# A change to a kernel

A Trainium2 kernel in raw Bass. Each change is traced through the code before it is run; then its result is given, and at the end why.

## The inputs

From the reference program:

~~~python
kernel_name = 'mk_macaron_d1_jaxref_r8_c119d0'
~~~

The reference program's inputs, by name, type and shape:

~~~text
L0_attn_hidden_states: float32 [4, 512, 256]
L0_attn_wq_a: float32 [256, 64]
L0_attn_q_a_norm_w: float32 [64]
L0_attn_wq_b: float32 [64, 2048]
L0_attn_wkv_a: float32 [256, 128]
L0_attn_kv_a_norm_w: float32 [64]
L0_attn_wkv_b: float32 [64, 2048]
L0_attn_wo: float32 [1024, 256]
L0_ffn_gate_kernel: float32 [256, 8]
L0_ffn_w0_kernel: float32 [8, 256, 512]
L0_ffn_w1_kernel: float32 [8, 256, 512]
L0_ffn_wo_kernel: float32 [8, 512, 256]
~~~

## The kernel

This version passes the check below. Parts that the changes do not touch are left out, as marked.

~~~python
import math
from contextlib import ExitStack, contextmanager
import numpy as np
import concourse.bass as bass
from concourse import mybir
F32 = mybir.dt.float32
F32R = mybir.dt.float32r
I32 = mybir.dt.int32
U32 = mybir.dt.uint32
ALU = mybir.AluOpType
ACT = mybir.ActivationFunctionType
AX = mybir.AxisListType
P = 128
B, S, D = 4, 512, 256
T = B * S
NT = T // P
GT = S // P
NG = NT // GT
KC = D // P
E, TOPK, MLP = 8, 2, 512
MC = MLP // P
REGION = T + P
TILES = (T * TOPK + E * (P - 1)) // P
SPARE = TILES - T * TOPK // P
ROW = D + 2
SKIP = 1 << 20
WEXP = 2 * KC * MLP + MC * D
WPIECE = WEXP // 3
NH, HD, ROPE = 16, 64, 64
HALF = ROPE // 2
PAIRS = NH // 2
SCALE = (HD + ROPE) ** -0.5
NPAIR = B * PAIRS
LN_EPS, RMS_EPS = 1e-5, 1e-6
F32_SHARED = 13 * S + P
F32R_SHARED = 4 * GT * 3 * HD + 8 * S + 2 * GT * 2 * P + 2 * 3 * P
def rope_tables():
# ... lines 38 to 46 left out
    ang = np.outer(np.arange(S, dtype=np.float64), freq)
    m = (0.1 * mscale * math.log(factor) + 1.0) / 1.0
    return (np.cos(ang) * m).astype(np.float32), (np.sin(ang) * m).astype(np.float32)
C_ID, C_UP, C_ONE = 0, P, 2 * P
# ... lines 51 to 58 left out
C_SIN = C_COS + S
C_ALL = C_SIN + S
# ... lines 61 to 93 left out
def build(nc, x_in, wq_a, qn_w, wq_b, wkv_a, kvn_w, wkv_b, wo, gate, w0, w1, wout, const, ids_in, out):
    xs = nc.dram_tensor("rows_by_expert", [E * REGION + SPARE * P, ROW], F32, kind="Internal").ap()
    xd = nc.dram_tensor("x_after_moe", [T, D], F32, kind="Internal").ap()
    invd = nc.dram_tensor("inverse_sums", [NPAIR, 2 * S], F32, kind="Internal").ap()
    atd = nc.dram_tensor("attended_transposed", [B * PAIRS * P, S], F32, kind="Internal").ap()
    ctx = ExitStack()
    with ctx:
# ... lines 101 to 106 left out
        bank = [ctx.enter_context(nc.psum_tensor(f"bank{k}", [P, 512], F32)) for k in range(8)]
        wraw = sb("expert_weights", [P, 2, WEXP])
        whi = sb("expert_weights_high", [P, 2 * WEXP], F32R)
        wlo = sb("expert_weights_low", [P, 2 * WEXP], F32R)
        parts = sb("split_rows_and_inner", [P, 2 * (3 * D + MLP)], F32R)
        cst = sb("constants", [P, C_ALL])
        ids = sb("token_ids", [P, NT], I32)
        gate_sb = sb("gate_weights", [P, KC, E])
        wproj = sb("attention_in_weights", [P, KC, 3 * HD])
        norm_w = sb("latent_norm_weights", [P, 2])
        rows = [sb(f"rows{u}", [P, GT, TOPK, ROW]) for u in range(2)]
        wpair = sb("query_weights", [P, PAIRS, 3, P])
        wvo = sb("value_out_weights", [P, PAIRS, D])
# ... lines 120 to 134 left out
        def area(at, shape, parts=P):
            n = int(np.prod(shape))
            v = shared[0:parts, at:at + n]
            names = "abcd"[:len(shape)]
            return v.rearrange(f"p ({' '.join(names)}) -> p {' '.join(names)}", **dict(zip(names, shape)))
# ... lines 140 to 143 left out
        ident, upper, ones = (cst[:, c:c + P] for c in (C_ID, C_UP, C_ONE))
# ... lines 145 to 157 left out
        topf = tiny([GT, TOPK])
# ... lines 159 to 168 left out
        slotf = tiny([TOPK, GT])
        slot = [tiny([TOPK, GT], U32) for _ in range(2)]
# ... lines 171 to 192 left out
        xgroup = [area(u * GT * D, [GT, D]) for u in range(2)]
        xall = area(0, [NT, D])
        o = NT * D
        stage_q = area(o, [NH * 2 * HD])
        stage_kv = area(o + 2048, [NH * 2 * HD], HD)
        stage_o = area(o + 4096, [NH, D], HD)
        qnT = area(o + 8192, [NH, HD], HD)
        knT = area(o + 9216, [NH, HD], HD)
        vT = area(o + 10240, [NH, HD], HD)
        o = 2 * GT * D
        ge_tab = area(o, [TILES, E])
        o = 2 * GT * D
        xslot = [area(o + k * ROW, [ROW]) for k in range(3)]
        o += 3 * ROW + 2
        gated = area(o, [MLP])
        inter = area(o + MLP, [MLP])
        ysb = [area(o + 2 * MLP + k * D, [D]) for k in range(3)]
        o = 2 * GT * D
        kEh, kOh, cq = (split_area(whi, k * B * S, [B, S]) for k in range(3))
        kEl, kOl = (split_area(wlo, k * B * S, [B, S]) for k in range(2))
        vh, vl = (split_area(wlo, 2 * B * S + k * B * GT * HD, [B, GT, HD]) for k in range(2))
        m = F32_SHARED
        xnT = area(m, [KC, S])
        proj = area(m + 1024, [GT, 3 * HD])
        psq = area(m + 1792, [GT, 3 * HD])
        keys = area(m + 2560, [GT, 3 * HD])
        cqn = area(m + 3328, [GT, P])
        rt = [area(m + 3840 + k * GT * HALF, [GT, HALF]) for k in range(4)]
        prob = [area(k * S, [S]) for k in range(2)]
        ropeA, ropeB, rope = (area((2 + k) * S, [S]) for k in range(3))
        raw, rawl, inv, att = ([area((5 + 2 * n + k) * S, [S]) for k in range(2)] for n in range(4))
        invT = area(13 * S, [P], 8)
        vcur = [split_area(split, par * 2 * GT * 3 * HD, [2, GT, 3 * HD]) for par in range(2)]
        o = 4 * GT * 3 * HD
        qh, ql = ([[split_area(split, o + (4 * k + 2 * par + hh) * S, [S]) for hh in range(2)] for par in range(2)]
                  for k in range(2))
        o += 8 * S
        pTh = [split_area(split, o + k * GT * 2 * P, [GT, 2 * P]) for k in range(2)]
        pTl = [split_area(parts, k * GT * 2 * P, [GT, 2 * P]) for k in range(2)]
        o += 2 * GT * 2 * P
# ... lines 233 to 242 stand in the diff
        own_v, own_a, own_p = sem("own_v"), sem("own_a"), sem("own_p")
        veps_ready, rstd_ready = sems("veps_ready", 3), sems("rstd_ready", 3)
        xn_ready, xn_psum = sems("xn_ready", 3), sems("xn_psum", 3)
        xn_sb0, xn_sb1 = sems("xn_sb_a", 3), sems("xn_sb_b", 3)
        xn_copied = sems("xn_copied", 2)
        logits_psum, diff_ready, e2_ready = sems("logits_psum", 2), sems("diff_ready", 2), sems("e2_ready", 2)
        mask_ready, ranks_psum = sems("mask_ready", 2), sems("ranks_psum", 2)
        slots_ready = sems("slots_ready", 2)
        scattered = [sems(f"scattered{f}_", 2) for f in range(2)]
        carry_ready, counts_psum, tables_ready, tails_zeroed = sems("carry_ready", 2), sems("counts_psum", 2), sems("tables_ready", 2), sems("tails_zeroed", 2)
        slots_in = [sems(f"slots_in{f}_", 3) for f in range(2)]
        w_in, whi_ready, wlo_ready = sems("expert_in", 2), sems("expert_high", 2), sems("expert_low", 2)
# ... lines 255 to 265 left out
        proj_psum, proj_sb, var2_ready, rms_ready = sem("proj_psum"), sem("proj_sb"), sem("var2_ready"), sem("rms_ready")
# ... lines 267 to 275 left out
        o_psum, raw_sb, rawl_sb, raw_added = sem("o_psum"), sem("raw_sb"), sem("raw_low_sb"), sem("raw_added")
        pinv_ready, invT_psum, invT_sb, inv_stored = sem("pinv_ready"), sem("invT_psum"), sem("invT_sb"), sem("inv_stored")
        inv_in = sems("inv_in", 2)
        att_ready, att_stored = sem("att_ready"), sems("att_stored", 2)
        attl_in = sems("attl_in", 2)
        wo_psum, x2_ready, out_stored = sem("wo_psum"), sem("x2_ready"), sems("out_stored", 2)
        block = ctx.enter_context(nc.Block())
        def expert_steps(eng, step):
# ... lines 284 to 286 left out
            with eng.Fori(1, TILES // 3 - 1) as i:
# ... lines 288 to 291 left out
        def head_pairs(eng, pair):
            for p in range(4):
                pair(p, p % 2)
            with eng.Fori(0, (NPAIR - 6) // 2) as i:
                for v in range(2):
                    pair(i * 2 + 4 + v, v)
            for p in (NPAIR - 2, NPAIR - 1):
# ... lines 299 to 306 left out
        def _(sp):
# ... lines 308 to 310 left out
            for g in range(NG):
                sp.dma_start(xall[:, g * GT:(g + 1) * GT, :],
                             x_in[g].rearrange("(t p) d -> p t d", p=P)).then_inc(x_in_sem[g], 16)
# ... lines 314 to 321 left out
            def load_expert(f, e):
                to = wraw[:, bass.ds(e % 2, 1), :].rearrange("p a n -> p (a n)")
                for at, w, chunks, n in ((0, w0, KC, MLP), (KC * MLP, w1, KC, MLP), (2 * KC * MLP, wout, MC, D)):
                    sp.dma_start(to[:, at:at + chunks * n].rearrange("p (c n) -> p c n", c=chunks),
                                 w[bass.ds(e, 1)].rearrange("a (c p) n -> p (a c) n", p=P)).then_inc(w_in[f], 16)
            load_expert(0, 0)
            load_expert(0, 1)
            sp.dma_start(xd, x_in.rearrange("b s d -> (b s) d")).then_inc(xd_copied, 16)
# ... lines 330 to 333 left out
            def moe(f):
                sp.wait_ge(tables_ready[f], 1)
                for e in range(E):
                    n = sp.value_load(cnt_i[0:1, e:e + 1], min_val=0, max_val=T)
                    sp.dma_start(xs[bass.ds(n + e * REGION, P), :], zrow[:, :]).then_inc(tails_zeroed[f], 16)
                sp.wait_ge(tails_zeroed[f], 16 * (E if f else E + SPARE))
                for u in range(2):
                    sp.wait_ge(scattered[f][u], 16 * GT * TOPK * NG // 2)
                sp.wait_ge(wlo_ready[f], 3)
                sp.wait_ge(w_in[f], 2 * 48)
                load_expert(f, 2)
                def load_rows(t, v, again):
                    at = sp.value_load(row_tab[0:1, bass.ds(t, 1)], min_val=0, max_val=E * REGION + (SPARE - 1) * P)
                    if again:
                        sp.wait_ge(tag_sb[f], t - 2)
                    sp.dma_start(xslot[v], xs[bass.ds(at, P), :]).then_inc(slots_in[f][v], 16)
                load_rows(0, 0, False)
                load_rows(1, 1, False)
                def step(i, k):
# ... lines 353 to 357 left out
                    e = sp.value_load(load_tab[0:1, bass.ds(t, 1)], min_val=0, max_val=E - 2)
                    with sp.If(e > 0):
                        sp.wait_ge(wlo_ready[f], e * 3)
# ... lines 361 to 366 left out
            for i in range(NG // 2):
                for u in range(2):
                    sp.wait_ge(xn_ready[1], i * 2)
                    sp.dma_start(xgroup[u], xd[bass.ds((i * 2 + u) * S, S), :]
                                 .rearrange("(t p) d -> p t d", p=P)).then_inc(x_in_sem[u], 16)
            def store(p, par, ready):
                at = sp.snap(p * P) if not isinstance(p, int) else p * P
                sp.wait_ge(att_ready, ready)
                sp.dma_start(atd[bass.ds(at, P), :], att[par]).then_inc(att_stored[par], 16)
            def spread(p, par):
                at = p if isinstance(p, int) else sp.snap(p)
                sp.wait_ge(invT_sb, p + 1)
                sp.dma_start(invd[bass.ds(at, 1), :].rearrange("a (k q) -> (a k) q", k=8), invT).then_inc(inv_stored, 16)
                sp.wait_ge(inv_stored, (p + 1) * 16)
                for hh in range(2):
# ... lines 382 to 411 stand in the diff
            own = Steps(pool, own_p)
            nc.gpsimd.memset(zrow[:, 0:D + 1], 0.0).then_inc(zrow_ready, 1)
            nc.gpsimd.memset(zrow[:, D + 1:ROW].bitcast(I32), SKIP).then_inc(zrow_ready, 1)
            def root(n, at, count):
                nc.gpsimd.tensor_tensor(rstd[:, bass.ds(at, count)], veps[:, bass.ds(at, count)],
                                        minus_half[:, 0:count], ALU.pow).then_inc(rstd_ready[n], 1)
            def scatter(f, i, u):
                pool.wait_ge(slots_ready[f], i * 2 + u + 1)
                pool.wait_ge(xn_copied[f], i * 2 + u + 1)
                for k in range(TOPK):
                    for j in range(GT):
                        nc.gpsimd.indirect_dma_start(
                            out=xs, out_offset=bass.IndirectOffsetOnAxis(ap=slot[u][:, k, j:j + 1], axis=0),
                            in_=rows[u][:, j, k, :], in_offset=None).then_inc(scattered[f][u], 16)
            def add_results(f, dst):
                def turn(i):
                    for v in range(3):
                        pool.wait_ge(y_sb[f], i * 3 + v + 1)
                        prev = (v - 1) % 3
                        pool.wait_ge(added[f][prev], (i + (v > 0)) * 16)
                        pool.sem_inc(add_due[f], 1)
                        nc.gpsimd.indirect_dma_start(
                            out=dst, out_offset=bass.IndirectOffsetOnAxis(
                                ap=tag[v][:, 1:2].bitcast(U32), axis=0),
                            in_=ysb[v], in_offset=None, bounds_check=T - 1, oob_is_err=False,
                            compute_op=ALU.add).then_inc(added[f][v], 16)
                turn(0)
                with pool.Fori(1, TILES // 3) as i:
                    turn(i)
            pool.wait_ge(const_in, 48)
            pool.wait_ge(veps_ready[0], 1)
            root(0, 0, NT)
            for i in range(NG // 2):
# ... lines 445 to 447 left out
            add_results(0, xd)
            for g in range(NG):
                pool.wait_ge(veps_ready[1], g + 1)
# ... lines 451 to 459 left out
            def load_weights(p, used):
                a = p % PAIRS if isinstance(p, int) else pool.snap(p % PAIRS)
                src = wpair[:, bass.ds(a, 1), :, :].rearrange("p a s n -> p (a s) n")
# ... lines 463 to 468 left out
            def load_values(p, par, used):
                if used is not None:
                    pool.wait_ge(o_psum, used)
                high, low = (src[:, bass.ds(p // PAIRS, 1), :, :] for src in (vh, vl))
# ... lines 473 to 475 left out
            def rope_sum(p, last_used):
# ... lines 477 to 479 left out
                nc.gpsimd.tensor_tensor(rope, ropeA, ropeB, ALU.add).then_inc(rope_ready, 1)
# ... lines 481 to 489 left out
            def add_lower(p, par):
                pool.wait_ge(raw_sb, p * 2 + 2)
                pool.wait_ge(rawl_sb, p * 2 + 2)
                nc.gpsimd.tensor_tensor(raw[par], raw[par], rawl[par], ALU.add).then_inc(raw_added, 1)
            def multiply(p, par, fills, stored):
                if stored is not None:
                    pool.wait_ge(att_stored[par], stored)
# ... lines 497 to 513 left out
            def pair(p, par, half):
                last = among(p, NPAIR - 1)
# ... lines 516 to 519 left out
                if not among(p, NPAIR - 2, NPAIR - 1):
# ... lines 521 to 529 left out
            with pool.Fori(0, (NPAIR - 6) // 2) as i:
                for v in range(2):
                    pair(i * 2 + 4 + v, v, i + 2)
            for p in (NPAIR - 2, NPAIR - 1):
                pair(p, p % 2, p // 2)
            multiply(NPAIR - 2, 0, NPAIR // 2, (NPAIR // 2 - 1) * 16)
            add_lower(NPAIR - 1, 1)
            multiply(NPAIR - 1, 1, NPAIR // 2, (NPAIR // 2 - 1) * 16)
            for i in range(NG // 2):
                for u in range(2):
                    g = i * 2 + u
                    pool.wait_ge(veps_ready[2], g + 1)
                    root(2, 0, GT)
                    scatter(1, i, u)
            for u in range(2):
                pool.wait_ge(out_stored[u], 16 * NG // 2)
            add_results(1, out.rearrange("b s d -> (b s) d"))
            for v in range(3):
                pool.wait_ge(added[1][v], 16 * TILES // 3)
# ... lines 549 to 569 stand in the diff
            own.settle()
            nc.scalar.mul(stage_q, stage_q, SCALE).then_inc(scaled_w, 1)
            for k, dst in enumerate((qnT, qnT, knT, knT, vT, vT)):
                act.wait_ge(fold_psum, k + 1)
                nc.scalar.copy(dst[:, (k % 2) * 8:(k % 2) * 8 + 8, :].rearrange("p h n -> p (h n)"),
                               bank[k][0:HD, :]).then_inc(wt_sb, 1)
            for k in range(2):
                act.wait_ge(fold_psum, 6 + k + 1)
                src = bank[6 + k][:, :].rearrange("p (a h n) -> p a h n", a=4, h=2)
                for hh in range(2):
                    last = nc.scalar.copy(wpair[:, 4 * k:4 * k + 4, 2, (1 - hh) * HD:(2 - hh) * HD], src[:, :, hh, :])
                last.then_inc(folded_w, 1)
            for k in range(4):
                act.wait_ge(fold_psum, 8 + k + 1)
                nc.scalar.copy(wvo[:, 2 * k:2 * k + 2, :].rearrange("p a n -> p (a n)"), bank[k][:, :]).then_inc(folded_w, 1)
            def split_high(f, e, piece):
                par = e % 2
                nc.scalar.copy(whi[:, bass.ds(par * WEXP + piece * WPIECE, WPIECE)],
                               wraw[:, bass.ds(par, 1), piece * WPIECE:(piece + 1) * WPIECE]
                               .rearrange("p a n -> p (a n)")).then_inc(whi_ready[f], 1)
            def moe(f):
                def xt_high(t, v):
                    act.wait_ge(xt_psum[f], t + 1)
                    nc.scalar.copy(xTh[:, v, :, :].rearrange("p c n -> p (c n)"), bank[0][:, 0:D]).then_inc(xth_sb[f], 1)
                def it_high(t):
                    act.wait_ge(it_psum[f], t + 1)
                    nc.scalar.copy(interTh[:, :, :].rearrange("p c n -> p (c n)"), bank[6][:, :]).then_inc(ith_sb[f], 1)
                def step(i, k):
# ... lines 598 to 600 left out
                    else:
                        e = act.value_load(split_tab[0:1, bass.ds(t, 1)], min_val=0, max_val=E - 1)
# ... lines 603 to 618 left out
                        split_high(f, e, piece)
                act.wait_ge(tables_ready[f], 1)
                expert_steps(act, step)
                it_high(TILES - 1)
            moe(0)
# ... lines 624 to 630 stand in the diff
                    act.wait_ge(kT_psum, g + 1)
                    nc.scalar.copy(kEh[:, g, :], bank[4][:, :]).then_inc(k_high, 1)
                    nc.scalar.copy(kOh[:, g, :], bank[5][:, :]).then_inc(k_high, 1)
                    nc.scalar.copy(cq[:, g, :], bank[6][:, :]).then_inc(k_high, 1)
            def exp(s, k, par, first):
# ... lines 636 to 641 left out
            def high_probs(p, k, first):
                act.wait_ge(pT_psum, p * 8 + k + 1)
                if k % 2 == 0 and not (first and k < 4):
                    act.wait_ge(o_psum, p * 4 + k // 2 - 1)
                nc.scalar.copy(pTh[k // 2 % 2][:, :, (k % 2) * P:(k % 2 + 1) * P],
                               bank[4 + k % 2][:, :].rearrange("p (c n) -> p c n", c=GT)).then_inc(pT_high, 1)
            def queries_latent(p, par, hh):
                act.wait_ge(qz_psum, p + 1)
                rows_ = (slice(HD, P), slice(0, HD))[hh]
                nc.scalar.copy(qh[par][hh][rows_], bank[7][rows_, :]).then_inc(qz_high, 1)
            def queries_rope(p, par, hh):
                act.wait_ge(rope_ready, p + 1)
                rows_ = (slice(0, HD), slice(HD, P))[hh]
                nc.scalar.copy(qh[par][hh][rows_], rope[rows_]).then_inc(rope_high, 1)
            def take_output(p, par, hh):
                rows_ = slice(hh * HD, (hh + 1) * HD)
                act.wait_ge(o_psum, p * 4 + hh * 2 + 2)
                if hh == 0 and not among(p, 0, 1):
                    act.wait_ge(att_ready, p - 1)
                nc.scalar.copy(raw[par][rows_], bank[6][rows_, :]).then_inc(raw_sb, 1)
            def take_inverse(p):
                act.wait_ge(invT_psum, p + 1)
                act.wait_ge(inv_stored, p * 16)
                nc.scalar.copy(invT, bank[7][0:8, 0:P]).then_inc(invT_sb, 1)
            def pair(p, par):
                first, last = among(p, 0), among(p, NPAIR - 1)
# ... lines 668 to 682 left out
            for hh in range(2):
                queries_latent(0, 0, hh)
            for hh in range(2):
                queries_rope(0, 0, hh)
            exp(0, 0, 0, True)
# ... lines 688 to 697 stand in the diff
            own = Steps(dve, own_v)
            V = nc.vector
            def ln_stats(x, at, tiles, signal):
                for j in range(tiles):
                    own.step(V.bn_stats(stats[:, j, :], x[:, j, :]))
                own.settle()
                for j in range(tiles):
                    own.step(V.bn_aggr(mv[:, bass.ds(at + j, 1), :].rearrange("p a b -> p (a b)"), stats[:, j, :]))
                own.settle()
                ins = V.tensor_scalar(veps[:, bass.ds(at, tiles)],
                                      mv[:, bass.ds(at, tiles), 1:2].rearrange("p a b -> p (a b)"),
                                      LN_EPS, None, ALU.add)
                if signal is None:
                    own.step(ins)
                else:
                    ins.then_inc(signal, 1)
            def ln_rows(n, x, at, g, u):
                for j in range(GT):
                    ins = V.tensor_scalar(rows[u][:, j, 0, 0:D], x[:, j, :],
# ... lines 717 to 729 stand in the diff
                for j in range(GT):
                    own.step(V.max(top[:, j, :], logit[:, j, :]))
                own.settle()
                for j in range(GT):
                    own.step(V.max_index(topi[:, j, :], top[:, j, :], logit[:, j, :]))
                own.settle()
                own.step(V.tensor_copy(topf, topi[:, :, 0:TOPK]))
# ... lines 737 to 742 left out
                V.tensor_tensor(mask, hot1, hot2, ALU.add).then_inc(mask_ready[f], 1)
                dve.wait_ge(e2_ready[f], g + 1)
                own.step(V.tensor_scalar(den, e2, 1.0, None, ALU.add))
                own.settle()
                own.step(V.reciprocal(rden, den))
                own.settle()
                V.tensor_scalar(rows[u][:, :, 0, D:D + 1], rden.unsqueeze(2), 0.5, None, ALU.mult)
                V.scalar_tensor_tensor(rows[u][:, :, 1, D:D + 1], e2.unsqueeze(2), 0.5, rden.unsqueeze(2),
                                       ALU.mult, ALU.mult)
# ... lines 752 to 757 stand in the diff
                                         region_at.unsqueeze(1).to_broadcast([P, GT, E]), ALU.add))
                own.settle()
                V.tensor_tensor(carry, carry, msum, ALU.add).then_inc(carry_ready[f], 1)
                own.step(V.tensor_tensor(pl1, place, hot1, ALU.mult))
                own.step(V.tensor_tensor(pl2, place, hot2, ALU.mult))
                own.settle()
                own.step(V.tensor_reduce(slotf[:, 0, :], pl1, AX.X, ALU.add))
                own.step(V.tensor_reduce(slotf[:, 1, :], pl2, AX.X, ALU.add))
                own.settle()
                V.tensor_copy(slot[u], slotf).then_inc(slots_ready[f], 1)
            def tables(f):
# ... lines 769 to 775 left out
                own.step(V.tensor_reduce(ntile, over, AX.X, ALU.add))
# ... lines 777 to 779 left out
                own.step(V.tensor_tensor_scan(tend, ntile, zero8, 0.0, ALU.add, ALU.add))
# ... lines 781 to 784 left out
                own.step(V.tensor_reduce(texp, ge_tab, AX.X, ALU.add))
# ... lines 786 to 788 left out
                own.step(V.tensor_reduce(tfirst, ge_tab, AX.X, ALU.add))
# ... lines 790 to 793 left out
                own.step(V.scalar_tensor_tensor(trow, tfirst, float(P), trow, ALU.mult, ALU.add))
# ... lines 795 to 800 left out
                for ahead, tab in ((1, split_tab), (2, load_tab)):
# ... lines 802 to 805 left out
                    own.step(V.tensor_scalar(trow, texp, 1.0, None, ALU.add))
# ... lines 807 to 812 left out
            def split_low(f, e, piece):
                par = e % 2
                dve.wait_ge(whi_ready[f], e * 3 + piece + 1)
                V.tensor_tensor(wlo[:, bass.ds(par * WEXP + piece * WPIECE, WPIECE)],
                                wraw[:, bass.ds(par, 1), piece * WPIECE:(piece + 1) * WPIECE].rearrange("p a n -> p (a n)"),
                                whi[:, bass.ds(par * WEXP + piece * WPIECE, WPIECE)].bitcast(F32),
                                ALU.subtract).then_inc(wlo_ready[f], 1)
            def moe(f):
                def xt_low(t, v):
                    dve.wait_ge(xth_sb[f], t + 1)
                    V.tensor_tensor(xTl[:, v, :, :].rearrange("p c n -> p (c n)"), bank[0][:, 0:D],
# ... lines 824 to 832 left out
                def keep_tag(t, i, k):
                    dve.wait_ge(added[f][k % 3], (i + k // 3) * 16)
                    V.tensor_copy(tag[k % 3].bitcast(I32), xslot[k % 3][:, D:ROW].bitcast(I32)).then_inc(tag_sb[f], 1)
                def scale(t, v):
                    dve.wait_ge(y_psum[f], t + 1)
                    dve.wait_ge(tag_sb[f], t + 1)
                    V.tensor_scalar(ysb[v], bank[7][:, 0:D], tag[v][:, 0:1], None, ALU.mult).then_inc(y_sb[f], 1)
                def step(i, k):
# ... lines 841 to 843 left out
                    else:
                        e = dve.value_load(split_tab[0:1, bass.ds(t, 1)], min_val=0, max_val=E - 1)
# ... lines 846 to 865 left out
            own.step(V.memset(carry, 0.0))
            own.step(V.memset(zero8, 0.0))
            dve.wait_ge(const_in, 48)
            for g in range(NG):
# ... lines 870 to 878 stand in the diff
            for two in range(2):
                src = q_rope_w[:, :, :, HD + two:2 * HD:2]
                for hh in range(2):
                    at = hh * HD
# ... lines 883 to 887 left out
            for i in range(NG // 2):
                if True:
                    for u in range(2):
                        g = i * 2 + u
                        dve.wait_ge(x_in_sem[u], (i + 2) * 16)
                        ln_stats(xgroup[u], 0, GT, veps_ready[1])
                        dve.wait_ge(rstd_ready[1], g + 1)
                        ln_rows(1, xgroup[u], 0, g, u)
                        dve.wait_ge(xn_psum[1], g * 2 + 2)
                        V.tensor_copy(xnT[:, 1, :], bank[1][:, :]).then_inc(xn_sb1[1], 1)
                        dve.wait_ge(proj_psum, g + 1)
# ... lines 899 to 903 left out
                        own.step(V.tensor_reduce(ssq, psq.rearrange("p t (a n) -> p t a n", a=3), AX.X, ALU.add))
                        own.settle()
                        V.tensor_scalar(rvar, ssq, 1.0 / HD, RMS_EPS, ALU.mult, ALU.add).then_inc(var2_ready, 1)
# ... lines 907 to 913 left out
                        for at in (0, 2 * HD):
                            own.step(V.tensor_tensor(keys[:, :, at:at + HALF], rt[0], rt[1], ALU.subtract))
                            own.step(V.tensor_tensor(keys[:, :, at + HALF:at + HD], rt[2], rt[3], ALU.add))
# ... lines 917 to 945 left out
            def take_output(p, par, hh):
                rows_, low_rows = slice(hh * HD, (hh + 1) * HD), slice((1 - hh) * HD, (2 - hh) * HD)
                dve.wait_ge(o_psum, p * 4 + hh * 2 + 2)
                if hh == 0 and not among(p, 0, 1):
                    dve.wait_ge(att_ready, p - 1)
                V.tensor_copy(rawl[par][rows_], bank[6][low_rows, :]).then_inc(rawl_sb, 1)
# ... lines 952 to 959 left out
            def pair(p, par):
                first, last = among(p, 0), among(p, NPAIR - 1)
# ... lines 962 to 981 left out
            row_max(0, 0)
            row_max(1, 1)
            head_pairs(dve, pair)
            invert_sums(NPAIR - 1, 1)
# ... lines 986 to 1026 stand in the diff
                mm(bank[3][:, 0:GT * E], upper, mask2, start=True, stop=False)
                for j in range(GT - 1):
                    mm(bank[3][:, (j + 1) * E:GT * E].rearrange("p (t e) -> p t e", e=E), ones,
                       mask[:, j:j + 1, :].to_broadcast([P, GT - 1 - j, E]), start=False, stop=False)
                mm(bank[3][:, 0:GT * E].rearrange("p (t e) -> p t e", e=E), ones,
                   carry.unsqueeze(1).to_broadcast([P, GT, E]), start=False, stop=True).then_inc(ranks_psum[f], 1)
            def counts(f):
                pe.wait_ge(carry_ready[f], NG)
                mm(bank[3][:, 0:E], ones, carry, start=True, stop=True).then_inc(counts_psum[f], 1)
            def moe(f):
                def xt(i, k):
# ... lines 1038 to 1040 left out
                    for c in range(KC):
                        last = tr(bank[0][:, c * P:(c + 1) * P], xslot[v][:, c * P:(c + 1) * P], ident)
                    last.then_inc(xt_psum[f], 1)
                def product(b, xh, xl, at, first, last):
                    n = b.shape[1]
                    mm(b, xh, whi[:, bass.ds(at, n)], start=first, stop=False)
                    mm(b, xh, wlo[:, bass.ds(at, n)], start=False, stop=False)
                    return mm(b, xl, whi[:, bass.ds(at, n)], start=False, stop=last)
                def hidden(t, v, at, part):
                    b, signal = ((bank[4], h0_psum), (bank[5], h1_psum))[part]
                    if part == 0:
# ... lines 1052 to 1055 left out
                    for c in range(KC):
                        last = product(b[:, :], xTh[:, v, c, :], xTl[:, v, c, :], at + (part * KC + c) * MLP,
                                       c == 0, c == KC - 1)
                    last.then_inc(signal[f], 1)
                def inner_transpose(t):
                    pe.wait_ge(inter_ready[f], t + 1)
                    pe.wait_ge(it_sb[f], t)
                    for c in range(MC):
                        last = tr(bank[6][:, c * P:(c + 1) * P], inter[:, c * P:(c + 1) * P], ident)
                    last.then_inc(it_psum[f], 1)
                def outer(t, at):
                    pe.wait_ge(it_sb[f], t + 1)
                    pe.wait_ge(y_sb[f], t)
                    for c in range(MC):
                        last = product(bank[7][:, 0:D], interTh[:, c, :], interTl[:, c, :],
                                       at + 2 * KC * MLP + c * D, c == 0, c == MC - 1)
                    last.then_inc(y_psum[f], 1)
                def expert_of(t):
                    return pe.value_load(exp_tab[0:1, bass.ds(t, 1)], min_val=0, max_val=E - 1)
                def step(i, k):
# ... lines 1076 to 1081 left out
                    pe.wait_ge(wlo_ready[f], e * 3 + 3)
# ... lines 1083 to 1086 left out
                    if not is_first(i, k):
                        outer(t - 1, before)
                pe.wait_ge(tables_ready[f], 1)
                xt(0, 0)
                expert_steps(pe, step)
# ... lines 1092 to 1100 stand in the diff
            wq_h = stage_q.rearrange("p (h n) -> p h n", h=NH)
            wkv_h = stage_kv.rearrange("p (h n) -> p h n", h=NH)
            for k, src in enumerate((wq_h[0:HD], wkv_h, wkv_h)):
                at = HD if k == 2 else 0
                for h in range(NH):
                    last = tr(bank[2 * k + h // 8][0:HD, (h % 8) * HD:(h % 8 + 1) * HD], src[:, h, at:at + HD], ident[0:HD, 0:HD])
# ... lines 1107 to 1109 left out
            for h in range(NH):
                for k in range(2):
                    last = mm(bank[6 + h // 8][k * HD:(k + 1) * HD, (h % 8) * HD:(h % 8 + 1) * HD], qnT[:, h, :], knT[:, h, :],
# ... lines 1113 to 1115 left out
            for h in range(NH):
                a = h // 2
                last = mm(bank[a // 2][(h % 2) * HD:(h % 2 + 1) * HD, (a % 2) * D:(a % 2 + 1) * D], vT[:, h, :], stage_o[:, h, :],
                          start=True, stop=True)
                if h % 4 == 3:
                    last.then_inc(fold_psum, 1)
            pe.wait_ge(folded_w, 6)
            pe.wait_ge(wa_ready, 1)
            moe(0)
# ... lines 1125 to 1131 stand in the diff
                        for c in range(KC):
                            last = mm(bank[2 + j // 2][:, (j % 2) * 3 * HD:(j % 2 + 1) * 3 * HD],
                                      xnT[:, c, j * P:(j + 1) * P], wproj[:, c, :], start=(c == 0), stop=(c == KC - 1))
                    last.then_inc(proj_psum, 1)
                    pe.wait_ge(keys_ready, g + 1)
                    for j in range(GT):
                        tr(bank[4][:, j * P:(j + 1) * P], keys[:, j, 0:P], ident)
                        tr(bank[5][:, j * P:(j + 1) * P], keys[:, j, HD:HD + P], ident)
                        last = tr(bank[6][:, j * P:(j + 1) * P], cqn[:, j, :], ident)
# ... lines 1141 to 1143 left out
            def queries(p, part):
                src = flat(cq[:, bass.ds(p // PAIRS, 1), :])
                if part == 0:
# ... lines 1147 to 1151 left out
                else:
                    pe.wait_ge((ropeA_sb, ropeB_sb)[part - 1], p + 1)
                mm(bank[7][:, :], wch[:, part, :], src, start=True, stop=False)
                mm(bank[7][:, :], wcl[:, part, :], src, start=False, stop=True)\
                    .then_inc((qa_psum, qb_psum, qz_psum)[part], 1)
            def scores(p, par, k):
# ... lines 1158 to 1161 left out
                high, low = (flat(t[:, bass.ds(p // PAIRS, 1), :]) for t in ((kEh, kOh)[hh], (kEl, kOl)[hh]))
                q_high, q_low = (t[par][hh][:, qt * P:(qt + 1) * P] for t in (qh, ql))
                mm(bank[k % 4][:, :], q_high, high, start=True, stop=False)
                mm(bank[k % 4][:, :], q_high, low, start=False, stop=False)
                mm(bank[k % 4][:, :], q_low, high, start=False, stop=True).then_inc(s_psum, 1)
            def transposed(p, k, first):
# ... lines 1168 to 1171 left out
                for c in range(GT):
                    last = tr(bank[4 + k % 2][:, c * P:(c + 1) * P], prob[k % 2][:, c * P:(c + 1) * P], ident)
                last.then_inc(pT_psum, 1)
            def attend(p, par, half, piece, first=False):
                hh, at = half // 2, slice((half % 2) * 2 * P, (half % 2 + 1) * 2 * P)
                if piece == 0:
# ... lines 1178 to 1180 left out
                    if half % 2 == 0 and not (first and half == 0):
                        pe.wait_ge(raw_sb, p * 2 + hh)
                        pe.wait_ge(rawl_sb, p * 2 + hh)
                cols = slice((1 - hh) * HD, (1 - hh) * HD + P)
                for c in (2 * piece, 2 * piece + 1):
                    mm(bank[6][:, at], vcur[par][:, 0, c, cols], pTh[half % 2][:, c, :], start=(c == 0), stop=False)
                    last = mm(bank[6][:, at], vcur[par][:, 1, c, cols], pTl[half % 2][:, c, :], start=False, stop=(c == GT - 1))
                if piece == 1:
                    last.then_inc(o_psum, 1)
            def inverse_transpose(p, par):
                pe.wait_ge(pinv_ready, p + 1)
                tr(bank[7][0:8, 0:P], pinv[par], ident).then_inc(invT_psum, 1)
            def pair(p, par):
                first, last = among(p, 0), among(p, NPAIR - 1)
                for k in range(8):
# ... lines 1196 to 1198 left out
                    elif not last:
# ... lines 1200 to 1202 left out
                    elif not first:
# ... lines 1204 to 1212 left out
                    if k == 7 and not among(p, NPAIR - 2, NPAIR - 1):
# ... lines 1214 to 1216 left out
            for part in range(3):
                queries(0, part)
            scores(0, 0, 0)
            scores(0, 0, 1)
            head_pairs(pe, pair)
            pe.wait_ge(invT_sb, NPAIR - 1)
# ... lines 1223 to 1240 stand in the diff
        "L0_attn_kv_a_norm_w", "L0_attn_wkv_b", "L0_attn_wo", "L0_ffn_gate_kernel", "L0_ffn_w0_kernel",
        "L0_ffn_w1_kernel", "L0_ffn_wo_kernel"]
def kernel(**inputs):
    import concourse.bacc as bacc
    from concourse.bass_utils import run_bass_kernel_spmd
# ... lines 1246 to 1250 left out
    out = nc.dram_tensor("out", (B, S, D), F32, kind="ExternalOutput").ap()
# ... lines 1252 to 1254 left out
~~~

## The check

Each version is built for the chip and then run in the instruction-level simulator with its race detector on. The run must end, and the outputs must be finite and agree with the reference within bounds. A version can fail by a data race, a semaphore race, a deadlock, NaN or inf, wrong values, a read of memory that it has not written, or a refusal by the build. The simulator fills memory that was never written with NaN and refuses most reads of bytes that still belong to an earlier tile.

## Change 1, to the kernel above

~~~diff
--- before.py
+++ after.py
@@ -233,10 +233,12 @@
         wch, wcl = (split_area(split, o + k * 3 * P, [3, P]) for k in range(2))
         xTh, xTl = (split_area(parts, k * 3 * D, [3, KC, P]) for k in range(2))
         interTh, interTl = (split_area(parts, 6 * D + k * MLP, [MC, P]) for k in range(2))
-        o = 2 * GT * D
+        late = wraw[:, :, :].rearrange("p a n -> p (a n)")
+        attl = [late[:, 0:PAIRS * S].rearrange("p (a n) -> p a n", a=PAIRS), area(F32_SHARED, [PAIRS, S])]
+        x2group = [late[:, PAIRS * S + k * GT * D:PAIRS * S + (k + 1) * GT * D].rearrange("p (a n) -> p a n", a=GT)
+                   for k in range(2)]
         xTr = [wvo[:, 0:KC * S // D, :].rearrange("p a n -> p (a n)").rearrange("p (c n) -> p c n", c=KC),
-               area(o, [KC, S])]
-        attl = [area(o + 1024 + k * PAIRS * S, [PAIRS, S]) for k in range(2)]
+               area(F32_SHARED + PAIRS * S, [KC, S])]
         const_in, x_in_sem = sem("const_in"), sems("x_group_in", NG)
         attw_in, xd_copied = sem("attw_in"), sem("xd_copied")
         zrow_ready = sem("zrow_ready")
@@ -382,30 +384,43 @@
                     sp.dma_start(inv[par][hh * HD:(hh + 1) * HD], invd[bass.ds(at, 1), hh * S:(hh + 1) * S].to_broadcast([HD, S])).then_inc(inv_in[par], 16)
             spread(0, 0)
             spread(1, 1)
-            with sp.Fori(0, NPAIR // 2 - 1) as i:
+            def turn(i):
                 for v in range(2):
                     store(i * 2 + v, v, i * 2 + v + 1)
                     spread(i * 2 + v + 2, v)
+            with sp.Fori(0, NPAIR // 2 - 2) as i:
+                turn(i)
+            def load_x(g):
+                if g > 1:
+                    sp.wait_ge(out_stored[g % 2], 16)
+                    sp.wait_ge(xn_ready[2], g - 1)
+                sp.dma_start(x2group[g % 2], xd[g * S:(g + 1) * S, :]
+                             .rearrange("(t p) d -> p t d", p=P)).then_inc(x_in_sem[g % 2], 16)
+            def load_attended(g):
+                if g > 1:
+                    sp.wait_ge(wo_psum, (g - 1) * GT)
+                for v in range(2):
+                    sp.wait_ge(att_stored[v], 16 * (g + 1) * PAIRS // 2)
+                sp.dma_start(attl[g % 2], atd[g * PAIRS * P:(g + 1) * PAIRS * P, :]
+                             .rearrange("(a p) s -> p a s", p=P)).then_inc(attl_in[g % 2], 16)
+            load_x(0)
+            load_attended(0)
+            load_x(1)
+            turn(NPAIR // 2 - 2)
+            sp.wait_ge(o_psum, NPAIR * 4)
+            load_attended(1)
             for v in range(2):
                 store(NPAIR - 2 + v, v, NPAIR - 1 + v)
-            for v in range(2):
-                sp.wait_ge(att_stored[v], 16 * NPAIR // 2)
-            sp.wait_ge(wlo_ready[0], 3 * E)
+            for g in range(NG):
+                sp.wait_ge(x2_ready, g * GT + GT)
+                sp.dma_start(out[g].rearrange("(t p) d -> p t d", p=P), x2group[g % 2]).then_inc(out_stored[g % 2], 16)
+                if g + 2 < NG:
+                    load_attended(g + 2)
+                    load_x(g + 2)
+            for u in range(2):
+                sp.wait_ge(out_stored[u], 16 * NG // 2)
             load_expert(1, 0)
             load_expert(1, 1)
-            for i in range(NG // 2):
-                for u in range(2):
-                    g = i * 2 + u
-                    sp.wait_ge(out_stored[u], i * 16)
-                    sp.wait_ge(xn_ready[2], i * 2)
-                    sp.dma_start(xgroup[u], xd[bass.ds(g * S, S), :]
-                                 .rearrange("(t p) d -> p t d", p=P)).then_inc(x_in_sem[u], 16)
-                    sp.wait_ge(wo_psum, i * 2 * GT)
-                    sp.dma_start(attl[u], atd[bass.ds(g * PAIRS * P, PAIRS * P), :]
-                                 .rearrange("(a p) s -> p a s", p=P)).then_inc(attl_in[u], 16)
-                    sp.wait_ge(x2_ready, g * GT + GT)
-                    sp.dma_start(out.rearrange("b s d -> (b s) d")[bass.ds(g * S, S), :]
-                                 .rearrange("(t p) d -> p t d", p=P), xgroup[u]).then_inc(out_stored[u], 16)
             moe(1)
         @block.gpsimd
         def _(pool):
@@ -549,21 +564,24 @@
         @block.scalar
         def _(act):
             own = Steps(act, own_a)
-            def xn_out(n, g, u, dst, freed, copies):
-                if copies:
-                    act.wait_ge(xn_ready[n], g + 1)
-                    nc.scalar.copy(rows[u][:, :, 1, 0:D], rows[u][:, :, 0, 0:D]).then_inc(xn_copied[n // 2], 1)
+            def copy_rows(f, g):
+                act.wait_ge(xn_ready[2 * f], g + 1)
+                nc.scalar.copy(rows[g % 2][:, :, 1, 0:D], rows[g % 2][:, :, 0, 0:D]).then_inc(xn_copied[f], 1)
+            def xt_out(n, g, dst, freed):
                 act.wait_ge(xn_psum[n], g * 2 + 1)
                 act.wait_ge(freed, g)
                 nc.scalar.copy(dst[:, 0, :], bank[0][:, :]).then_inc(xn_sb0[n], 1)
-            def route(f, i, u):
-                g = i * 2 + u
-                xn_out(2 * f, g, u, xTr[f], logits_psum[f], True)
+            def choice_exp(f, g):
                 act.wait_ge(diff_ready[f], g + 1)
                 nc.scalar.activation(e2, diff, ACT.Exp).then_inc(e2_ready[f], 1)
-            for i in range(NG // 2):
-                for u in range(2):
-                    route(0, i, u)
+            copy_rows(0, 0)
+            xt_out(0, 0, xTr[0], logits_psum[0])
+            for g in range(NG):
+                if g + 1 < NG:
+                    copy_rows(0, g + 1)
+                choice_exp(0, g)
+                if g + 1 < NG:
+                    xt_out(0, g + 1, xTr[0], logits_psum[0])
             act.wait_ge(attw_in, 16 * 9)
             own.step(nc.scalar.activation(stage_q, stage_q, ACT.Copy, scale=norm_w[:, 0:1]))
             own.step(nc.scalar.activation(stage_kv, stage_kv, ACT.Copy, scale=norm_w[0:HD, 1:2]))
@@ -624,7 +642,7 @@
             for i in range(NG // 2):
                 for u in range(2):
                     g = i * 2 + u
-                    xn_out(1, g, u, xnT, proj_psum, False)
+                    xt_out(1, g, xnT, proj_psum)
                     act.wait_ge(proj_psum, g + 1)
                     act.wait_ge(keys_ready, g)
                     nc.scalar.copy(proj[:, 0:2, :].rearrange("p t n -> p (t n)"), bank[2][:, 0:6 * HD]).then_inc(proj_sb, 1)
@@ -688,10 +706,10 @@
             head_pairs(act, pair)
             take_output(NPAIR - 1, 1, 1)
             take_inverse(NPAIR - 1)
-            for i in range(NG // 2):
-                for u in range(2):
-                    g = i * 2 + u
-                    route(1, i, u)
+            for g in range(NG):
+                copy_rows(1, g)
+                xt_out(2, g, xTr[1], logits_psum[1])
+                choice_exp(1, g)
             moe(1)
         @block.vector
         def _(dve):
@@ -717,13 +735,15 @@
                                           mv[:, bass.ds(at + j, 1), 0:1].rearrange("p a b -> p (a b)"),
                                           rstd[:, bass.ds(at + j, 1)], ALU.subtract, ALU.mult)
                 ins.then_inc(xn_ready[n], 1)
-            def route(f, x, i, u):
-                g = i * 2 + u
+            def norm_rows(f, g, x):
+                dve.wait_ge(scattered[f][g % 2], g // 2 * (16 * GT * TOPK))
+                ln_rows(2 * f, x, g * GT if f == 0 else 0, g, g % 2)
+            def xt_out(n, g, dst):
+                dve.wait_ge(xn_psum[n], g * 2 + 2)
+                V.tensor_copy(dst[:, 1, :], bank[1][:, :]).then_inc(xn_sb1[n], 1)
+            def choose(f, g):
+                u = g % 2
                 dve.wait_ge(slots_ready[f], g)
-                dve.wait_ge(scattered[f][u], i * (16 * GT * TOPK))
-                ln_rows(2 * f, x, g * GT if f == 0 else 0, g, u)
-                dve.wait_ge(xn_psum[2 * f], g * 2 + 2)
-                V.tensor_copy(xTr[f][:, 1, :], bank[1][:, :]).then_inc(xn_sb1[2 * f], 1)
                 dve.wait_ge(logits_psum[f], g + 1)
                 own.step(V.tensor_copy(logit.rearrange("p t e -> p (t e)"), bank[2][:, 0:GT * E]))
                 own.settle()
@@ -752,6 +772,8 @@
                 for k in range(TOPK):
                     own.step(V.tensor_copy(rows[u][:, :, k, D + 1:ROW].bitcast(I32),
                                            ids[:, bass.ds(g * GT, GT)].unsqueeze(2)))
+            def find_slots(f, g):
+                u = g % 2
                 dve.wait_ge(ranks_psum[f], g + 1)
                 own.step(V.tensor_reduce(msum, mask.rearrange("p t e -> p e t"), AX.X, ALU.add))
                 own.step(V.tensor_tensor(place, bank[3][:, 0:GT * E].rearrange("p (t e) -> p t e", e=E),
@@ -870,9 +892,17 @@
                 dve.wait_ge(x_in_sem[g], 16)
                 ln_stats(xall[:, g * GT:(g + 1) * GT, :], g * GT, GT, veps_ready[0] if g == NG - 1 else None)
             dve.wait_ge(rstd_ready[0], 1)
-            for i in range(NG // 2):
-                for u in range(2):
-                    route(0, xall[:, (i * 2 + u) * GT:(i * 2 + u + 1) * GT, :], i, u)
+            def norm_first(g):
+                norm_rows(0, g, xall[:, g * GT:(g + 1) * GT, :])
+            norm_first(0)
+            xt_out(0, 0, xTr[0])
+            for g in range(NG):
+                if g + 1 < NG:
+                    norm_first(g + 1)
+                choose(0, g)
+                if g + 1 < NG:
+                    xt_out(0, g + 1, xTr[0])
+                find_slots(0, g)
             tables(0)
             dve.wait_ge(scaled_w, 1)
             q_rope_w = stage_q.rearrange("p (a h n) -> p a h n", a=PAIRS, h=2)
@@ -986,41 +1016,50 @@
             take_output(NPAIR - 1, 1, 1)
             own.step(V.memset(carry, 0.0))
             own.settle()
-            for i in range(NG // 2):
-                if True:
-                    for u in range(2):
-                        g = i * 2 + u
-                        dve.wait_ge(x_in_sem[u], (i + 4) * 16)
-                        for j in range(GT):
-                            t = g * GT + j
-                            dve.wait_ge(wo_psum, t + 1)
-                            V.tensor_tensor(xgroup[u][:, j, :], xgroup[u][:, j, :], bank[6][:, 0:D], ALU.add).then_inc(x2_ready, 1)
-                        dve.wait_ge(x2_ready, g * GT + GT)
-                        ln_stats(xgroup[u], 0, GT, veps_ready[2])
-                        dve.wait_ge(rstd_ready[2], g + 1)
-                        route(1, xgroup[u], i, u)
+            def second_route(g, part):
+                if g >= 0:
+                    if part == 0:
+                        xt_out(2, g, xTr[1])
+                    elif part == 1:
+                        choose(1, g)
+                    elif part == 2:
+                        find_slots(1, g)
+            for g in range(NG):
+                x = x2group[g % 2]
+                dve.wait_ge(x_in_sem[g % 2], (g // 2 + 4) * 16)
+                for j in range(GT):
+                    t = g * GT + j
+                    dve.wait_ge(wo_psum, t + 1)
+                    V.tensor_tensor(x[:, j, :], x[:, j, :], bank[5 + j % 2][:, 0:D], ALU.add).then_inc(x2_ready, 1)
+                    second_route(g - 1, j)
+                dve.wait_ge(x2_ready, g * GT + GT)
+                dve.wait_ge(xn_ready[2], g)
+                ln_stats(x, 0, GT, veps_ready[2])
+                dve.wait_ge(rstd_ready[2], g + 1)
+                norm_rows(1, g, x)
+            for part in range(3):
+                second_route(NG - 1, part)
             tables(1)
             moe(1)
         @block.tensor
         def _(pe):
             mm, tr = nc.tensor.matmul, nc.tensor.transpose
-            def xn_transpose(n, g, u):
+            def xn_transpose(n, g):
                 pe.wait_ge(xn_ready[n], g + 1)
                 for c, freed in ((0, xn_sb0[n]), (1, xn_sb1[n])):
                     pe.wait_ge(freed, g)
                     for j in range(GT):
-                        last = tr(bank[c][:, j * P:(j + 1) * P], rows[u][:, j, 0, c * P:(c + 1) * P], ident)
+                        last = tr(bank[c][:, j * P:(j + 1) * P], rows[g % 2][:, j, 0, c * P:(c + 1) * P], ident)
                     last.then_inc(xn_psum[n], 1)
-                pe.wait_ge(xn_sb0[n], g + 1)
-                pe.wait_ge(xn_sb1[n], g + 1)
-            def route(f, i, u):
-                g = i * 2 + u
-                xn_transpose(2 * f, g, u)
+            def logits(f, g):
+                pe.wait_ge(xn_sb0[2 * f], g + 1)
+                pe.wait_ge(xn_sb1[2 * f], g + 1)
                 for j in range(GT):
                     for c in range(KC):
                         last = mm(bank[2][:, j * E:(j + 1) * E], xTr[f][:, c, j * P:(j + 1) * P], gate_sb[:, c, :],
                                   start=(c == 0), stop=(c == KC - 1))
                 last.then_inc(logits_psum[f], 1)
+            def ranks(f, g):
                 pe.wait_ge(mask_ready[f], g + 1)
                 pe.wait_ge(carry_ready[f], g)
                 mask2 = mask.rearrange("p t e -> p (t e)")
@@ -1092,9 +1131,12 @@
                 inner_transpose(TILES - 1)
                 outer(TILES - 1, pe.snap((expert_of(TILES - 1) % 2) * WEXP))
             pe.wait_ge(const_in, 48)
-            for i in range(NG // 2):
-                for u in range(2):
-                    route(0, i, u)
+            xn_transpose(0, 0)
+            for g in range(NG):
+                logits(0, g)
+                if g + 1 < NG:
+                    xn_transpose(0, g + 1)
+                ranks(0, g)
             counts(0)
             pe.wait_ge(scaled_w, 1)
             pe.wait_ge(tables_ready[0], 1)
@@ -1125,7 +1167,9 @@
             for i in range(NG // 2):
                 for u in range(2):
                     g = i * 2 + u
-                    xn_transpose(1, g, u)
+                    xn_transpose(1, g)
+                    pe.wait_ge(xn_sb0[1], g + 1)
+                    pe.wait_ge(xn_sb1[1], g + 1)
                     pe.wait_ge(proj_sb, g)
                     pe.wait_ge(k_low, g)
                     for j in range(GT):
@@ -1223,18 +1267,29 @@
             inverse_transpose(NPAIR - 1, 1)
             for piece in range(2):
                 attend(NPAIR - 1, 1, 3, piece)
-            for i in range(NG // 2):
-                for u in range(2):
-                    g = i * 2 + u
-                    pe.wait_ge(attl_in[u], i * 16 + 16)
-                    for j in range(GT):
-                        t = g * GT + j
-                        pe.wait_ge(x2_ready, t)
-                        for a in range(PAIRS):
-                            last = mm(bank[6][:, 0:D], attl[u][:, a, j * P:(j + 1) * P], wvo[:, a, :],
-                                      start=(a == 0), stop=(a == PAIRS - 1))
-                        last.then_inc(wo_psum, 1)
-                    route(1, i, u)
+            def second_route(g, part):
+                if g >= 0:
+                    if part == 0:
+                        xn_transpose(2, g)
+                    elif part == 1:
+                        logits(1, g)
+                    elif part == 2:
+                        ranks(1, g)
+            for g in range(NG):
+                pe.wait_ge(attl_in[g % 2], g // 2 * 16 + 16)
+                for j in range(GT):
+                    t = g * GT + j
+                    if t == 1:
+                        pe.wait_ge(raw_sb, 2 * NPAIR)
+                        pe.wait_ge(rawl_sb, 2 * NPAIR)
+                    pe.wait_ge(x2_ready, max(t - 1, 0))
+                    for a in range(PAIRS):
+                        last = mm(bank[5 + j % 2][:, 0:D], attl[g % 2][:, a, j * P:(j + 1) * P], wvo[:, a, :],
+                                  start=(a == 0), stop=(a == PAIRS - 1))
+                    last.then_inc(wo_psum, 1)
+                    second_route(g - 1, j)
+            for part in range(3):
+                second_route(NG - 1, part)
             counts(1)
             moe(1)
 _INS = ["L0_attn_hidden_states", "L0_attn_wq_a", "L0_attn_q_a_norm_w", "L0_attn_wq_b", "L0_attn_wkv_a",
~~~

### Trace

1. The diff in order.
   - Views: `attl[0]` and `x2group[0..1]` move into `wraw`; `attl[1]` and `xTr[1]` move to `F32_SHARED` offsets.
   - SP: last turn of the store loop peeled; `load_x` and `load_attended` hoisted; `wlo_ready[0]` wait dropped; `load_expert(1, 0)` and `(1, 1)` now come after the `out_stored` waits.
   - ACT: `xn_out`/`route` split into `copy_rows`, `xt_out`, `choice_exp`.
   - DVE: `route` split into `norm_rows`, `xt_out`, `choose`, `find_slots`; second pass interleaved with the adds, banks 5 and 6.
   - PE: `xn_transpose`, `logits`, `ranks` split and interleaved likewise.

2. Sizes. WEXP = 2·2·512 + 4·256 = 3072, so `wraw` holds 6144 floats per partition. `attl[0]` takes 0..4095, `x2group[0]` 4096..5119, `x2group[1]` 5120..6143. It fits exactly. `attl[1]` plus `xTr[1]` need 5120 floats after F32_SHARED, against F32R_SHARED = 3072+4096+2048+768 = 9984. No overflow.

3. Does dropping `sp.wait_ge(wlo_ready[0], 3 * E)` expose `wraw` at `load_x(0)`? SP reaches it after 14 turns, whose `att_ready` waits need DVE's and PE's attention work. That follows `moe(0)` on both, and PE's `pe.wait_ge(wlo_ready[f], e * 3 + 3)` covers the last split if the trailing tiles name expert 7; the table lines are left out. DVE's queue is in order in any case. No fault is shown here.

4. Attended loads. The loop runs i = 0..13, storing pairs 0..27; `load_attended(0)` needs 64 on each `att_stored`, `load_attended(1)` 128, g = 2 192, g = 3 256 = 16·16. Can partial increments of a later store meet 64? `multiply` waits `att_stored[par]` before refilling `att[par]`, so each parity has one store in flight. Exact.

5. Is there a cycle at `sp.wait_ge(o_psum, NPAIR * 4)` = 128? Before it, `turn(14)` has issued stores 28, 29 and spreads 30, 31. Spread 31 needs `invT_sb` 32, from ACT's `take_inverse(31)`, which follows its wait for `o_psum` 128; PE's last `attend` needs neither remaining store. The wait is then already met. It also frees `vcur` and `qh`, which `attl[1]` covers. No cycle.

6. First route, f = 0. DVE: `norm_first(0)`, `xt_out(0)`, then trip 0: `norm_first(1)`, `choose(0)`, `xt_out(1)`, `find_slots(0)`. ACT: `copy_rows(1)` waits `xn_ready` 2, given before DVE's choice. PE: `logits(0)`, `xn_transpose(1)` waiting `xn_sb0`, `xn_sb1` at 1, `ranks(0)`. Trip 1 normalises g = 2 into `rows[0]`, waiting for `scattered[0][0]` ≥ 128, the eight scatters of g = 0, whose slots came at the end of trip 0. Trip 2 does the same with `rows[1]`; trip 3 adds nothing ahead.

7. Is `xTr` overwritten under the matmuls? `xt_out(0, g + 1)` follows `choose(0, g)`, which waits `logits_psum` g+1 on DVE; ACT waits the same count through `freed`. Bank 2 is rewritten after `ranks(g)` has passed `mask_ready` g+1, beyond the logit copy. Bank 3 is rewritten by the next group's `ranks` only at `mask_ready` g+2, after `place` was read. `mask` is rewritten after `find_slots(g)` waited `ranks_psum`. These are covered.

8. Second pass banks. Tile t uses bank 5 + t%2, and PE waits `x2_ready` ≥ t-1, so add t-2 is done. For t = 1, bank 6 is freed by `raw_sb` and `rawl_sb` at 64. For t = 0, bank 5 was last read by the probability copies; the final attends consume those copies. Free.

9. Second-pass progress. For g = 1, j = 0..2 DVE and PE both do parts of route 0 in the same order. Pool does `root(2)` for g, then `scatter(1, g)` waiting `slots_ready[1]` g+1, set by DVE at j = 2 of group g+1, before that group's `veps_ready[2]`. DVE's wait for `rstd_ready[2]` g+2 can be met. No deadlock.

10. `x2group` reuse for g = 2, 3: `load_x(2)` waits `out_stored[0]` 16 and `xn_ready[2]` 1; `load_x(3)` waits `out_stored[1]` 16 and `xn_ready[2]` 2. Both the store's read and DVE's normalising read are covered. `x_in_sem` runs 16, 32, 48, 64, 80, matching (g//2+4)·16. `load_attended(2)` waits `wo_psum` 4 and `(3)` waits 8.

11. What protects `x2group` when the experts are reloaded? SP's g = 3 trip waits `x2_ready` 16, stores, waits `out_stored[u]` 32, then runs `load_expert(1, 0)` and `(1, 1)`. Expert 1 starts at 3072: w0 3072..4095, w1 4096..5119, wout 5120..6143. So w1 lands on `x2group[0]` and wout exactly on `x2group[1]`.

12. `x2group[0]`, g = 2: DVE's tile adds of g = 3 follow `norm_rows(1, 2, x)`, and `x2_ready` 16 follows `second_route(2, 2)`, which waits on PE results built from `xn_ready[2]` 3. Ordered. `attl[0]` was read by g = 2 matmuls, counted in `wo_psum` and so in `x2_ready`. Ordered.

13. `x2group[1]`, g = 3: after `x2_ready` 16 DVE runs `ln_stats(x, 0, GT, veps_ready[2])`, waits `rstd_ready[2]` 4 from Pool, then `norm_rows(1, 3, x)`, reading `x[:, j, :]`. SP's path from `x2_ready` 16 to the wout load includes only the out store. `load_x` asks for at most `xn_ready[2]` 2; no SP wait asks for 4. `load_expert` waits on nothing, and the `tables_ready[1]` wait in `moe(1)` comes after it. `out_stored` shows the store's read finished, not DVE's.

14. The Trainium skill's engine overview says the engines run in parallel and synchronise only through semaphores, so the wout DMA write and DVE's two reads of 5120..6143 are unordered. The previous order loaded experts while the x group lived in `xgroup`, outside `wraw`; the move created this overlap.

15. Weighing: everything before the end of the second pass closes. The unordered pair in step 13 exists on every run, whatever the timing: a write-after-read race on `wraw`, which the race detector should report. Wrong values would follow only if the weights landed before normalising ended. The forecast is a data race on `x2group[1]` against `load_expert(1, 1)`.

Verdict before the run: it fails with a data race (chance of passing: 8 in 100).

### Result

The version failed with a data race.

~~~text
RaceCondition: Single-core race (core 0)
WRITE(expert_weights) without proper synchronization with prior op READ(expert_weights) which is DVE instruction #1431, but this WRITE is only synchronized with DVE instructions through #1430. The current op is SDMA packets on HWDGE queue of SP (qSPDynamicHW) engines 0,1,2,3,4,5,6,7,8,9,10,11,12,13,14,15 (#244 on engine 0).
Prior Instruction I-6032 : DVE BNStats wait:S[xn_ready2]>=3 out=[dt.float32@small_set:[[1056, 128], [1, 6]]] in=[dt.float32@expert_weights_set+5120:[[6144, 128], [1, 256]]]  update:S[own_v]++1
Current Instruction I-942 :  SP DMACopy out=[dt.float32@expert_weights_set+5120:[[6144, 128], [256, 4], [1, 256]]] in=[dt.float32@L0_ffn_wo_kernel_set+131072:[[256, 128], [32768, 4], [1, 256]]] queue=qSPDynamicHW mode=Copy oob_is_err=True cce_op=AluOpType.bypass single_packet=False ant_dge_precooked=True  update:S[expert_in1]+=16
~~~

## Trying a fix

Step 13 names this pair: the message's DVE `BNStats` read and SP's write both start at `expert_weights_set+5120`, which is `x2group[1]`, under `load_expert(1, 1)`. SP needs `xn_ready[2]` at `NG`, signalled after both DVE reads of group 3.

~~~diff
--- before.py
+++ after.py
@@ -420,4 +420,5 @@
             for u in range(2):
                 sp.wait_ge(out_stored[u], 16 * NG // 2)
+            sp.wait_ge(xn_ready[2], NG)
             load_expert(1, 0)
             load_expert(1, 1)
~~~

`ln_rows` raises `xn_ready[2]` once per group, after its last row, so the count 4 orders both statistics and normalising reads before the expert loads. The new wait needs Pool's fourth `root(2)`, which depends on the scatter of group 2 and nothing that SP issues later, so no cycle appears. The remaining risk is another race in the second expert pass that this early stop hid. Chance of passing: 89 in 100.

The patched version passed the check.

The pass confirms that `sp.wait_ge(xn_ready[2], NG)` closes the reported pair, that SP does not deadlock on it, and that the check finds no later race; the patched version was not run on a chip. It cures the fault. It gives up the overlap of `load_expert(1, 0)` with group 3's normalising: that load fills only floats 0..3071, below `x2group` and on `attl[0]`, whose last reads `x2_ready` 16 already covers, so the wait could stand between the two loads; that placement was not run.

## Why change 1 failed

The deciding rule, from the Trainium skill's architecture overview, is that engines run in parallel and are ordered only by semaphores. A wait therefore covers only what precedes its increments. Before the change the group sat in `xgroup`, outside `wraw`, so the expert loads touched none of it. A chip could overwrite rows with weights before they are normalised; not run.

The trace in hindsight. The forecast was right. Steps 11 and 13 decided it: the overlap, and the SP path that passes only through the out store. Step 3 rested partly on the left-out table lines and on DVE's queue order; steps 4, 5 and 8 also touch partly printed attention code. The patched version's pass settles those doubts as far as the simulator checks them: the early loads into `wraw`, the hoisted attended loads and the banks 5 and 6 raise no objection there.

To carry over. When a buffer is moved into memory that a later prefetch refills, list every reader of it, and check that the prefetch is ordered after each of them, directly or through a chain of waits; a wait on the output store's completion covers the store's read and what was ordered before the store, not another engine's read that may come later.
